# A change to a kernel

A Trainium2 kernel in raw Bass. Each change is traced through the code before it is run; then its result is given, and at the end why.

## The inputs

From the reference program:

~~~python
kernel_name = 'mk_macaron_d1_jaxref_r4_98a085'
_drawn_inputs = setup_inputs
def setup_inputs(seed: int=0):
    np.random.seed(seed)
    _w = jnp.asarray
    def _L0_attn_setup():
        import jax, jax.numpy as jnp
        import numpy as np
        B, T = (4, 512)
        D_MODEL = 256
        N_HEADS = 8
        HEAD_DIM = 64
        KV_LRANK = 64
        def _orthogonalize_per_head(w):
            chunks = w.reshape(N_HEADS, HEAD_DIM, D_MODEL)
            def ns(m):
                A = m @ m.T
                Bm = 1.5 * jnp.eye(HEAD_DIM, dtype=m.dtype) - 0.5 * A
                return Bm @ m
            return jax.vmap(ns)(chunks).reshape(w.shape)
        key = jax.random.key(seed)
        ks = jax.random.split(key, 6)
        def lin(k, out_dim, in_dim):
            bound = 1.0 / np.sqrt(in_dim)
            return jax.random.uniform(k, (out_dim, in_dim), jnp.float32, -bound, bound)
        Wq = _orthogonalize_per_head(lin(ks[0], N_HEADS * HEAD_DIM, D_MODEL))
        return {'x': jax.random.normal(ks[1], (B, T, D_MODEL), jnp.float32), 'Wq': Wq, 'Wkv_down': lin(ks[2], KV_LRANK, D_MODEL), 'Wk_up': lin(ks[3], N_HEADS * HEAD_DIM, KV_LRANK), 'Wv_up': lin(ks[4], N_HEADS * HEAD_DIM, KV_LRANK), 'Wo': lin(ks[5], D_MODEL, N_HEADS * HEAD_DIM)}
    _L0_attn_in = _L0_attn_setup()
    def _L0_ffn_setup():
        import jax, jax.numpy as jnp
        import numpy as np
        B, S, H, I, E = (2, 1024, 256, 128, 8)
        key = jax.random.key(seed)
        ks = jax.random.split(key, 5)
        scale_h = 1.0 / np.sqrt(H)
        scale_i = 1.0 / np.sqrt(I)
        return {'hidden_states': jax.random.normal(ks[0], (B, S, H), dtype=jnp.float32), 'gate_w': jax.random.normal(ks[1], (E, H), dtype=jnp.float32) * scale_h, 'w_gate': jax.random.normal(ks[2], (E, I, H), dtype=jnp.float32) * scale_h, 'w_up': jax.random.normal(ks[3], (E, I, H), dtype=jnp.float32) * scale_h, 'w_down': jax.random.normal(ks[4], (E, H, I), dtype=jnp.float32) * scale_i}
    _L0_ffn_in = _L0_ffn_setup()
    _d = {'L0_attn_x': _L0_attn_in['x'], 'L0_attn_Wq': _L0_attn_in['Wq'], 'L0_attn_Wkv_down': _L0_attn_in['Wkv_down'], 'L0_attn_Wk_up': _L0_attn_in['Wk_up'], 'L0_attn_Wv_up': _L0_attn_in['Wv_up'], 'L0_attn_Wo': _L0_attn_in['Wo'], 'L0_ffn_gate_w': _L0_ffn_in['gate_w'], 'L0_ffn_w_gate': _L0_ffn_in['w_gate'], 'L0_ffn_w_up': _L0_ffn_in['w_up'], 'L0_ffn_w_down': _L0_ffn_in['w_down']}
    _x0 = _d['L0_attn_x']
    _d['L0_attn_x'] = jax.random.normal(jax.random.fold_in(jax.random.key(seed), 1), (4, 1024, 256), dtype=_x0.dtype)
    del _x0
    return _d
def setup_inputs(seed=0):
    import zlib
    import numpy as np
    out = dict(_drawn_inputs(seed))
    spreads = {}
    factors = {'L0_attn_Wq': 3.989,
     'L0_attn_Wkv_down': 4.05,
     'L0_attn_Wk_up': 3.821,
     'L0_attn_Wv_up': 3.5,
     'L0_attn_Wo': 3.448}
    for name, (base, spread) in spreads.items():
        noise = np.random.default_rng([zlib.crc32(name.encode()), seed]).standard_normal(out[name].shape)
        drawn = base * np.exp(spread * noise) if base else spread * noise
        out[name] = jnp.asarray(drawn.astype(out[name].dtype))
    for name, factor in factors.items():
        out[name] = (out[name] * factor).astype(out[name].dtype)
    return out
~~~

## The kernel

This version passes the check below. Parts that the changes do not touch are left out, as marked.

~~~python
from contextlib import ExitStack
import concourse.bass as bass
from concourse import mybir
from concourse.alu_op_type import AluOpType as ALU
ACT = mybir.ActivationFunctionType
F32 = mybir.dt.float32
BF16 = mybir.dt.bfloat16
F32R = mybir.dt.float32r
I32 = mybir.dt.int32
AX_X = mybir.AxisListType.X
ds = bass.ds
P = 128
# ... lines 13 to 15 left out
SEQ = 1024
TOK = BATCH * SEQ
NT = TOK // P
# ... lines 19 to 26 left out
QT = SEQ // P
# ... lines 28 to 30 left out
MAXES = QT * 2
# ... lines 32 to 40 left out
ROW_PAIRS = QT // 2
# ... lines 42 to 44 left out
ROUTE_PAIR = PAIRS - 1
XS = D + 4
SCALE_AT, SHIFT_AT, ID_AT = D, D + 1, D + 2
AHEAD = BATCH // 2 * QT
# ... lines 49 to 58 left out
JOINED = NT // 2
# ... lines 60 to 63 left out
TILES = {"f1": SLOT_TILES, "f2": SLOT_TILES_2}
DONE = {"f1": 0, "f2": SLOT_TILES}
TURN = {"f1a": 1, "f1b": 2, "a": 3, "b": 4}
# ... lines 67 to 75 left out
def build(nc, x_in, gate_t, w_gu, w_dn, w_q, w_k, w_v, w_o_t, w_kvd, out):
    with ExitStack() as ctx:
# ... lines 78 to 80 left out
        def sem(name):
            if name not in sems:
                sems[name] = ctx.enter_context(nc.semaphore(name))
            return sems[name]
# ... lines 85 to 107 left out
        before = sb("before", [P, P])
# ... lines 109 to 113 left out
        st = sb("st", [P, 8, NT])
        slots = sb("slots", [P, NT], I32)
        slot_row = sb("slot_row", [P, NT], I32)
        token_of = sb("token_of", [P, SLOT_TILES], I32)
# ... lines 118 to 126 left out
        tile_experts = sb("tile_experts", [P, (SLOT_TILES_2 + LAG) // RING + 1], I32)
        logits = sb("logits", [P, NT * EXPERTS])
        small = sb("small", [P, 8, EXPERTS])
        small_i = sb("small_i", [P, EXPERTS], I32)
        maxes = sb("maxes", [P, MAXES * 2])
        top_q = sb("top_q", [P, 2 * QT])
        shift_t = sb("shift_t", [QT, 2, P], F32R)
# ... lines 134 to 169 left out
        def row_out(t):
# ... lines 171 to 173 left out
            name, uses = (("in{}_f1", len(range(k % RING, SLOT_TILES, RING))), ("gathered{}", JOINED // RING),
# ... lines 175 to 191 left out
        EXPERT_ROWS = {"f1": (rows_in, rows_t, silu_g, hid, hid_t), "f2": (scaled_2, rows_t_2, silu_g_2, hid_2, hid_t_2)}
# ... lines 193 to 240 left out
            pe.wait_ge(sem("x_loaded0"), 16)
            turn(0)
            turn(1)
            pe.wait_ge(sem("x_loaded1"), 16)
            turn(2)
            turn(3)
            pe.wait_ge(sem("gate_ready"), 1)
            logits_of(0)
            pe.wait_ge(sem("x_loaded2"), 16)
            turn(4)
            logits_of(2)
            turn(5)
            back(0)
            pe_ranks_late(pe, "f1a", AHEAD)
            logits_of(4)
            pe.wait_ge(sem("x_loaded3"), 16)
            turn(6)
            turn(7)
            pe_tokens(pe, 0)
            logits_of(6)
            back(1)
        def act_router(act):
            def copy_rows(n):
                act.wait_ge(sem("logit_rows"), 2 * n + 2)
                nc.scalar.activation(logit_rows[:, n, :], banks[6 + n], ACT.Copy).then_inc(sem("logit_rows_copied"), 1)
            def columns(q):
                for c in range(DC):
                    act.wait_ge(sem("x_turned"), DC * q + c + 1)
                    if q >= 4:
                        act.wait_ge(sem("logit_rows"), (q - 4) // 2 + 1)
                    nc.scalar.activation(x_cols[q % 4][:, c, :], banks[2 * (q % 2) + c], ACT.Copy) \
# ... lines 272 to 278 stand in the diff
            act_exp_top_late(act, "f1a", 0, AHEAD)
            for n in range(AHEAD_PAIRS):
                if n == AHEAD_PAIRS - 1:
                    act_hot_id(act, 0)
                for j in range(2):
                    act_scaled_row(act, 2 * n + j)
# ... lines 285 to 291 stand in the diff
            dve.wait_ge(sem("gate_zeroed"), 1)
            nc.vector.scalar_tensor_tensor(
                gate_c[:, :, 0:EXPERTS], banks[4][:, 0:EXPERTS].unsqueeze(1).to_broadcast([P, DC, EXPERTS]), -1.0 / D,
                gate_w[:, :, :], ALU.mult, ALU.add).then_inc(sem("gate_ready"), 1)
            def stats_of(g):
                dve.wait_ge(sem(f"x_loaded{g}"), 16)
                for t in range(g * NT // LOADS, (g + 1) * NT // LOADS):
                    tile_stats(t, "f1")
            stats_of(0)
            stats_of(1)
            dve_variance(dve, "f1", 0, AHEAD)
            stats_of(2)
            dve_scale(dve, "f1", 0, AHEAD, 0)
            dve.wait_ge(sem("masks"), 3)
            dve_logits(dve, 0)
            dve_one_hot_late(dve, "f1a", 0, AHEAD)
            dve.wait_ge(sem("x_tail"), 2)
            dve_weight_late(dve, "f1a", 0, AHEAD)
            dve_starts_late(dve, "f1a", 0, AHEAD, 0, small[:, 5, :])
            dve.wait_ge(sem("tables"), 3)
            dve_slots_late(dve, "f1a", 0, AHEAD)
            dve_hot_hi(dve, 0)
            dve_hot_lo(dve, 0, 0)
            dve_hot_lo(dve, 0, 1)
            dve_tokens(dve, 0)
            dve_codes_early(dve, "f1", small[:, 5, :])
            stats_of(3)
            dve_variance(dve, "f1", AHEAD, NT)
        link_count = [0]
        def link(ins):
            link_count[0] += 1
            ins.then_inc(sem("dve_link"), 1)
            nc.vector.wait_ge(sem("dve_link"), link_count[0])
        def tile_stats(t, tag):
            nc.vector.bn_stats(stats[:, ds(t, 1), :], x_tile(t)).then_inc(sem(f"stats_{tag}"), 1)
        def dve_stats(dve, tag, t0, t1, part=0):
            dve_variance(dve, tag, t0, t1)
            dve_scale(dve, tag, t0, t1, part)
        def dve_variance(dve, tag, t0, t1):
            dve.wait_ge(sem(f"stats_{tag}"), t1)
            total, diff, var = (st[:, j, t0:t1] for j in range(3))
            half = stats[:, t0:t1, :]
            nc.vector.tensor_tensor(total, half[:, :, 1], half[:, :, 4], ALU.add)
            link(nc.vector.tensor_tensor(diff, half[:, :, 1], half[:, :, 4], ALU.subtract))
            nc.vector.tensor_tensor(var, half[:, :, 2], half[:, :, 5], ALU.add)
# ... lines 337 to 357 stand in the diff
            link(nc.vector.tensor_copy(
                half.rearrange("p (g i e) -> p g i e", g=4, i=GROUP),
                banks[4 + n].rearrange("p (i g w) -> p i g w", i=GROUP, w=QUAD)[:, :, :, 0:EXPERTS]
                .rearrange("p i g w -> p g i w")))
        def dve_hot_hi(dve, h):
            ts = slice(h * AHEAD, (h + 1) * AHEAD)
            at_row, lo, top = st[:, 1, ts], st[:, 2, ts], st[:, 6, ts]
            highs = [P, AHEAD, AHEAD_TILES]
            dve.wait_ge(sem("slots_late"), h + 1)
            link(nc.vector.tensor_scalar(slot_row[:, ts], slots[:, ts], 7, 7, ALU.logical_shift_right,
                                         ALU.logical_shift_left))
            link(nc.vector.tensor_copy(at_row, slot_row[:, ts]))
            nc.vector.tensor_tensor(hot_hi[:, h, :, :], at_row.unsqueeze(2).to_broadcast(highs),
                                    row0[:, 0:AHEAD_TILES].unsqueeze(1).to_broadcast(highs), ALU.is_equal) \
                .then_inc(sem("hot_hi_f1"), 1)
            link(nc.vector.tensor_tensor(lo, top, at_row, ALU.subtract))
            dve.wait_ge(sem("hot_hi_f1"), h + 1)
            nc.vector.tensor_tensor(hot_id[:, h, :, 0, :], hot_hi[:, h, :, :],
                                    count_p[:, 0:AHEAD].unsqueeze(2).to_broadcast(highs), ALU.mult) \
                .then_inc(sem("hot_id_f1"), 1)
        def dve_hot_lo(dve, h, part):
            t0 = h * AHEAD + part * QT
            lows = [P, QT, P]
            nc.vector.tensor_tensor(hot_lo[:, t0:t0 + QT, :], st[:, 2, t0:t0 + QT].unsqueeze(2).to_broadcast(lows),
                                    count_p[:, :].unsqueeze(1).to_broadcast(lows), ALU.is_equal) \
                .then_inc(sem("hot_lo_f1"), 1)
        def dve_tokens(dve, h):
            dve.wait_ge(sem("tokens_f1"), h + 1)
            parts = banks[4 + h][:, 0:2 * AHEAD_TILES].rearrange("p (a h) -> p a h", a=2)
            in_tile, ids = (scratch(SPACE["f1b" if h else "f1a"][1], n * AHEAD_TILES, AHEAD_TILES) for n in range(2))
            link(nc.vector.tensor_copy(in_tile, parts[:, 1, :]))
            link(nc.vector.scalar_tensor_tensor(ids, parts[:, 0, :], float(P), in_tile, ALU.mult, ALU.add))
# ... lines 390 to 392 left out
        SPACE = {"f1a": (arena_a[:, 6144:6544], arena_a[:, 6544:6800]),
                 "f1b": (arena_a[:, 7720:8040], arena_a[:, 6800:7056]),
                 "a": (ps_m[0], ps_m[1]), "b": (arena_a[:, 6144:6464], arena_a[:, 6464:6784])}
        RANKS = {"f1a": banks[6][:, 0:2 * P], "f1b": banks[7][:, 0:2 * P],
                 "a": ps_x[:, 0:2 * P], "b": banks[5][:, 2 * P:HALF]}
        LATE_LOGITS = banks[5][:, 0:2 * P]
        def scratch(bank, at, n, shape=None):
            v = bank[:, at:at + n * (shape or 1)]
            return v.rearrange("p (t e) -> p t e", e=shape) if shape else v
# ... lines 402 to 404 left out
        def down_bank(tag, k):
            return banks[6 + k % 2 if tag == "f2" else 6][:, 0:D]
# ... lines 407 to 409 left out
        def dve_codes_early(dve, tag, ends):
            space = SPACE["a" if tag == "f2" else "f1a"][0]
            kept_ends, cmp_a = scratch(space, 320, EXPERTS), scratch(space, 0, EARLY, EXPERTS)
            code = scratch(space, 352, EARLY_GROUPS)
            padded, digit = tile_digits(EARLY_GROUPS)
            wide = [P, EARLY, EXPERTS]
            if tag == "f2":
# ... lines 417 to 422 left out
            link(nc.vector.tensor_reduce(cnt, cmp_a, AX_X, ALU.add))
            link(nc.vector.tensor_scalar(cnt, cnt, float(EXPERTS - 1), None, ALU.min))
            link(nc.vector.tensor_copy(code, digit(RING + LAG - 1)))
            for j in range(RING + LAG - 2, -1, -1):
                link(nc.vector.scalar_tensor_tensor(code, code, float(EXPERTS), digit(j), ALU.mult, ALU.add))
            nc.vector.tensor_copy(tile_experts[:, 0:EARLY_GROUPS], code).then_inc(sem(f"tile_expert_{tag}"), 1)
        GROUPS_2 = (SLOT_TILES_2 + LAG) // RING + 1
        def dve_counts_late(dve, ends_a, ends_b):
            padded, _ = tile_digits(GROUPS_2)
            cmp_a = arena_a[:, 7168:7168 + SLOT_TILES_2 * EXPERTS].rearrange("p (t e) -> p t e", e=EXPERTS)
            cnt = padded[:, LAG:LAG + SLOT_TILES_2]
            nc.vector.memset(padded[:, 0:LAG], 0.0)
            nc.vector.memset(padded[:, LAG + SLOT_TILES_2:], 0.0)
            for t0, n, ends in ((0, AHEAD_TILES, ends_a), (AHEAD_TILES, LATE_TILES, ends_b)):
                wide = [P, n, EXPERTS]
                link(nc.vector.tensor_tensor(cmp_a[:, t0:t0 + n, :], ends.unsqueeze(1).to_broadcast(wide),
                                             row0[:, 0:n].unsqueeze(2).to_broadcast(wide), ALU.is_le))
            link(nc.vector.tensor_reduce(cnt, cmp_a, AX_X, ALU.add))
            link(nc.vector.tensor_scalar(cnt, cnt, float(EXPERTS - 1), None, ALU.min))
        def dve_codes_late(dve, tag):
            _, digit = tile_digits(GROUPS_2)
            code = arena_a[:, 7700:7700 + GROUPS_2]
            link(nc.vector.tensor_copy(code, digit(RING + LAG - 1)))
            for j in range(RING + LAG - 2, -1, -1):
                link(nc.vector.scalar_tensor_tensor(code, code, float(EXPERTS), digit(j), ALU.mult, ALU.add))
            nc.vector.tensor_copy(tile_experts[:, EARLY_GROUPS:GROUPS_2], code[:, EARLY_GROUPS:]) \
                .then_inc(sem(f"tile_expert_{tag}"), 1)
        def dve_variance_late(dve, g, t0, t1):
            n = t1 - t0
            dve.wait_ge(sem("stats_f2"), t1)
            space = SPACE[g][1]
            kept_half, half = scratch(space, 0, n, 6), stats[:, t0:t1, :]
            total, diff, var = (scratch(space, 144 + j * AHEAD, n) for j in range(3))
            by_side = st[:, 1, t0:t1]
            link(nc.vector.tensor_copy(kept_half, half))
            nc.vector.tensor_tensor(total, kept_half[:, :, 1], half[:, :, 4], ALU.add)
            nc.vector.tensor_tensor(var, kept_half[:, :, 2], half[:, :, 5], ALU.add)
            link(nc.vector.tensor_tensor(diff, kept_half[:, :, 1], half[:, :, 4], ALU.subtract))
            link(nc.vector.tensor_copy(by_side, diff))
# ... lines 462 to 479 stand in the diff
            wide = [P, n, EXPERTS]
            lg = logits[:, t0 * EXPERTS:t1 * EXPERTS].rearrange("p (t e) -> p t e", e=EXPERTS)
            rank, top = scratch(SPACE[g][1], 0, n, EXPERTS), scratch(SPACE[g][1], 128, n)
            which = st[:, 6, t0:t1]
            link(nc.vector.tensor_reduce(top, lg, AX_X, ALU.max))
            nc.vector.tensor_tensor(st[:, 7, t0:t1], top, st[:, 4, t0:t1], ALU.mult).then_inc(sem("top_late"), 1)
            link(nc.vector.tensor_tensor(rank, top.unsqueeze(2).to_broadcast(wide), lg, ALU.is_equal))
            link(nc.vector.tensor_tensor(rank, rank, small[:, 7, :].unsqueeze(1).to_broadcast(wide), ALU.mult))
            link(nc.vector.tensor_reduce(which, rank, AX_X, ALU.max))
            nc.vector.memset(hot_late[:, n, :], 0.0).then_inc(sem("one_hot_late"), 1)
            nc.vector.tensor_tensor(hot_late[:, 0:n, :], rank, which.unsqueeze(2).to_broadcast(wide), ALU.is_equal) \
                .then_inc(sem("one_hot_late"), 1)
        def dve_weight_late(dve, g, t0, t1):
            weight = scratch(SPACE[g][1], 128, t1 - t0)
            dve.wait_ge(sem("exp_top_late"), TURN[g])
            link(nc.vector.tensor_scalar(weight, st[:, 3, t0:t1], 1.0, None, ALU.add))
            link(nc.vector.reciprocal(weight, weight))
            nc.vector.tensor_tensor(x_all[:, t0:t1, SCALE_AT], weight, st[:, 4, t0:t1], ALU.mult) \
                .then_inc(sem("scale_late"), 1)
            nc.vector.tensor_tensor(x_all[:, t0:t1, SHIFT_AT], weight, st[:, 5, t0:t1], ALU.mult) \
                .then_inc(sem("scale_late"), 1)
        def dve_starts_late(dve, g, t0, t1, slot0, ends):
            n = t1 - t0
            space = SPACE[g][0]
            ranks = scratch(space, 0, n + 1, EXPERTS)
            u, v, up = (scratch(space, 264 + j * EXPERTS, EXPERTS) for j in range(3))
            by_side, base = small[:, 0, :], small[:, 1, :]
            dve.wait_ge(sem("scale_late"), 2 * TURN[g])
            dve.wait_ge(sem("ranks_late"), TURN[g])
            nc.vector.tensor_copy(ranks, scratch(RANKS[g], 0, n + 1, EXPERTS)).then_inc(sem("ranks_kept_late"), 1)
            dve.wait_ge(sem("ranks_kept_late"), TURN[g])
            link(nc.vector.tensor_scalar(u, ranks[:, n, :], float(P - 1), None, ALU.add))
            link(nc.vector.tensor_copy(small_i[:, :], u))
            link(nc.vector.tensor_scalar(small_i[:, :], small_i[:, :], 7, 7, ALU.logical_shift_right,
                                         ALU.logical_shift_left))
# ... lines 515 to 517 left out
            while s < EXPERTS:
                link(nc.vector.tensor_copy(by_side, u))
                nc.vector.tensor_copy(v[:, 0:s], u[:, 0:s])
                link(nc.vector.tensor_tensor(v[:, s:EXPERTS], u[:, s:EXPERTS], by_side[:, 0:EXPERTS - s], ALU.add))
# ... lines 522 to 524 left out
            link(nc.vector.scalar_tensor_tensor(base, up, -1.0, ends, ALU.mult, ALU.add))
            if slot0:
                link(nc.vector.tensor_scalar(base, base, float(slot0), None, ALU.add))
        def dve_slots_late(dve, g, t0, t1):
            n = t1 - t0
            space = SPACE[g][0]
            wide = [P, n, EXPERTS]
            ranks, chosen = scratch(space, 0, n + 1, EXPERTS), scratch(space, 136, n, EXPERTS)
            base, top = small[:, 1, :], st[:, 6, t0:t1]
            link(nc.vector.tensor_tensor(chosen, ranks[:, 0:n, :], base.unsqueeze(1).to_broadcast(wide), ALU.add))
            link(nc.vector.tensor_tensor(chosen, chosen, hot_late[:, 0:n, :], ALU.mult))
            link(nc.vector.tensor_reduce(top, chosen, AX_X, ALU.add))
            nc.vector.tensor_copy(slots[:, t0:t1], top).then_inc(sem("slots_late"), 1)
# ... lines 538 to 548 left out
        def act_exp_top_late(act, g, t0, t1):
            act.wait_ge(sem("top_late"), TURN[g])
            nc.scalar.activation(st[:, 3, t0:t1], st[:, 7, t0:t1], ACT.Exp, scale=-1.0) \
                .then_inc(sem("exp_top_late"), 1)
# ... lines 553 to 578 left out
        def dve_back(dve, m):
            dve.wait_ge(sem("back_turned"), m + 1)
            to = logits[:, m * QT * EXPERTS:(m + 1) * QT * EXPERTS]
# ... lines 582 to 584 left out
        def pe_tokens(pe, h):
            pe.wait_ge(sem("hot_id_f1"), 2 * h + 2)
            for i in range(AHEAD):
                if i % QT == 0:
                    pe.wait_ge(sem("hot_lo_f1"), 2 * h + i // QT + 1)
# ... lines 590 to 628 left out
        def pe_fold(pe, p):
            if p == 0:
                pe.wait_ge(sem("raw_loaded"), 96)
                pe.wait_ge(sem("ranks_kept_late"), TURN["f1b"])
# ... lines 633 to 650 left out
        def pe_experts(pe, tag):
            source, turned, _, hidden, hidden_t = EXPERT_ROWS[tag]
            def in_range(t):
                return not isinstance(t, int) or 0 <= t < TILES[tag]
            def turn(t, k):
                if tag == "f1":
# ... lines 657 to 685 left out
            def down(t, k, e):
                pe.wait_ge(sem("hid_t"), t + 1 + DONE[tag])
                if tag == "f1" and t:
                    pe.wait_ge(sem("y_ready_f1"), t)
                if tag == "f2" and t >= 2:
# ... lines 691 to 693 left out
            def tile(t, k, ahead):
# ... lines 695 to 710 left out
                if tag == "f1":
                    inside(t)
            def inside(t):
                if FOLD_AT <= t < FOLD_AT + PAIRS:
                    pe_fold(pe, t - FOLD_AT)
                if t == RANKS_AT:
                    pe_ranks_late(pe, "f1b", AHEAD)
# ... lines 718 to 723 left out
            if tag == "f2":
                pe_ranks_late(pe, "b", NT - AHEAD)
            expert_tiles(pe, tag, tile)
        def act_experts(act, tag):
# ... lines 728 to 745 left out
                act.wait_ge(sem("y_ready_f1"), t + 1)
                act.dma_start(sorted_y[h][row:row + P, :], y_rows[:, k, :]).then_inc(y_sent(t)[0], 16)
            def scale_in(t, k):
                act.wait_ge(sem(f"in{t % LOADING}_f2"), 16 * (loaded_before(t % LOADING) + t // LOADING + 1))
                if old(t, RING):
                    act.wait_ge(sem("in_turned"), t - RING + 1 + DONE["f2"])
                row = row_in(k)
                nc.scalar.activation(scaled_2[:, k % RING, :], row[:, 0:D], ACT.Identity,
                                     bias=row[:, SHIFT_AT:SHIFT_AT + 1],
                                     scale=row[:, SCALE_AT:SCALE_AT + 1]).then_inc(sem("scaled_f2"), 1)
            def copy_hidden(t, k):
                act.wait_ge(sem("hid_turned"), t + 1 + DONE[tag])
                if old(t, 2):
                    act.wait_ge(sem("down"), t - 1 + DONE[tag])
                nc.scalar.activation(hidden_t[:, k % 2, :], HID_BANK, ACT.Copy).then_inc(sem("hid_t"), 1)
            def tile(t, k, ahead):
                if tag == "f1" and FOLD_AT < t <= FOLD_AT + PAIRS:
                    act_fold(act, t - FOLD_AT - 1)
                if in_range(t):
                    silu(t, k)
                if tag == "f1":
                    if in_range(t - LAG):
                        y_out(t - LAG, (k - LAG) % RING)
                    if in_range(t - LAG - 1):
                        store(t - LAG - 1, (k - LAG - 1) % RING)
                    if 1 <= t <= ROUTING:
                        copy_hidden(t - 1, (k - 1) % RING_2)
                    inside(t)
                else:
                    if in_range(t + 3):
                        scale_in(t + 3, (k + 3) % RING_2)
# ... lines 777 to 784 stand in the diff
                        act_scaled_row(act, AHEAD + row)
                if t == TOKENS_AT - 1:
                    act_hot_id(act, 1)
# ... lines 788 to 793 stand in the diff
                act_exp_top_late(act, "b", AHEAD, NT)
                copy_in(0, 0)
                copy_in(1, 1)
            expert_tiles(act, tag, tile)
        def dve_experts(dve, tag):
            _, turned, silu_in, hidden, hidden_t = EXPERT_ROWS[tag]
            def in_range(t):
                return not isinstance(t, int) or 0 <= t < TILES[tag]
            def copy_in(t, k):
                dve.wait_ge(sem("in_turned"), t + 1 + DONE[tag])
                if old(t, 2):
                    dve.wait_ge(sem("gate_up"), t - 1 + DONE[tag])
                nc.vector.tensor_copy(turned[:, k % 2, :], banks[k % 2][:, 0:D]).then_inc(sem("rows"), 1)
            def copy_hidden(t, k):
                dve.wait_ge(sem("hid_turned"), t + 1 + DONE[tag])
                if old(t, 2):
                    dve.wait_ge(sem("down"), t - 1 + DONE[tag])
                nc.vector.tensor_copy(hidden_t[:, k % 2, :], HID_BANK).then_inc(sem("hid_t"), 1)
            def gated(t, k):
                dve.wait_ge(sem("silu"), t + 1 + DONE[tag])
                if old(t, 2):
                    dve.wait_ge(sem("hid_turned"), t - 1 + DONE[tag])
                nc.vector.tensor_tensor(hidden[:, k % 2, :], silu_in[:, k % 2, :], banks[2 + k % 2][:, INNER:2 * INNER],
                                        ALU.mult).then_inc(sem("hid"), 1)
            def finish_row(t, k):
                dve.wait_ge(sem("down"), t + 1 + DONE["f2"])
                row = row_in(k)[:, 0:D]
                nc.vector.scalar_tensor_tensor(row, down_bank(tag, k), 0.5, row, ALU.mult, ALU.add) \
                    .then_inc(sem("y_ready_f2"), 1)
            def tile(t, k, ahead):
                if in_range(t):
# ... lines 825 to 827 left out
                if tag == "f1" and t > ROUTING and in_range(t - 1):
                    copy_hidden(t - 1, (k - 1) % RING_2)
                if tag == "f2" and in_range(t - LAG):
                    finish_row(t - LAG, (k - LAG) % RING_2)
                if tag == "f2":
# ... lines 833 to 835 left out
            def inside(t):
                if t == -2:
                    dve_scale(dve, "f1", AHEAD, NT, 1)
                elif t == -1:
                    dve_logits(dve, 1)
                    dve_one_hot_late(dve, "f1b", AHEAD, NT)
                elif t == 2:
                    dve_weight_late(dve, "f1b", AHEAD, NT)
                elif t == 3:
                    dve_starts_late(dve, "f1b", AHEAD, NT, 0, small[:, 6, :])
                elif t == 4:
                    dve_slots_late(dve, "f1b", AHEAD, NT)
# ... lines 848 to 855 left out
                elif t == TOKENS_AT + 4:
                    dve_codes_late(dve, "f1")
                elif t >= BACK_AT:
                    i = t - BACK_AT
                    for n in range(i * QT // BACK_TILES, (i + 1) * QT // BACK_TILES):
                        dve_gathered(dve, n // RING, n % RING)
            def route_late(t):
                if t == 1:
                    dve_counts_late(dve, small[:, 5, :], small[:, 6, :])
                elif t == 3:
                    dve_codes_late(dve, "f2")
            if tag == "f1":
# ... lines 868 to 875 left out
        def pool_row_out(pool, t):
            rows, row = out.rearrange("b s d -> (b s) d"), row_in(t % RING_2)
            pool.wait_ge(sem("y_ready_f2"), t + 1)
            pool.indirect_dma_start(rows, bass.IndirectOffsetOnAxis(ap=row[:, ID_AT:ID_AT + 1].bitcast(I32), axis=0),
# ... lines 880 to 910 left out
        def pool_gather(pool):
# ... lines 912 to 914 left out
            for t in range(JOINED):
# ... lines 916 to 918 left out
                if t == QT:
# ... lines 920 to 927 left out
        def pool_join(pool, t):
            pool.indirect_dma_start(x_tile(t), None, sorted_y[1][:, :],
                                    bass.IndirectOffsetOnAxis(ap=slots[:, t:t + 1], axis=0), compute_op=ALU.add) \
                .then_inc(sem(f"joined{(t - JOINED) // GROUP}"), 16)
        def dve_gathered(dve, i, k):
            t = RING * i + k
            dve.wait_ge(sem(f"gathered{k}"), 16 * i + 16)
            nc.vector.tensor_tensor(x_tile(t), rows_back[:, k, :], x_tile(t), ALU.add).then_inc(sem("ffn_added"), 1)
            dve.wait_ge(sem("ffn_added"), t + 1)
            tile_stats(t, "att")
        def dve_joined(dve, g):
            dve.wait_ge(sem(f"joined{g}"), 16 * GROUP)
            for t in range(JOINED + g * GROUP, JOINED + (g + 1) * GROUP):
                tile_stats(t, "att")
# ... lines 942 to 966 left out
        def dve_shift(dve, n, u, c):
            dve.wait_ge(sem("max_taken"), n)
            cols = slice(c * QT, (c + 1) * QT)
# ... lines 970 to 974 left out
        def pe_shift(pe, u, c):
            pe.wait_ge(sem("shift_made"), u + 1)
            nc.tensor.transpose(ps_x[0:QT, 0:P], top_q[:, c * QT:(c + 1) * QT], ident[:, :]) \
                .then_inc(sem("shift_turned"), 1)
        def act_shift(act, u, c):
            act.wait_ge(sem("shift_turned"), u + 1)
            nc.scalar.activation(shift_t[:, c, :], ps_x[0:QT, 0:P], ACT.Copy, scale=-1.0) \
                .then_inc(sem("shift_copied"), 1)
        def sp_shift(sp, u, c):
            sp.wait_ge(sem("shift_copied"), u + 1)
            for a in range(2):
                sp.dma_start(shift_row[a * HD:a * HD + 1, c * HALF:(c + 1) * HALF].bitcast(F32),
                             shift_t[a * QT // 2:(a + 1) * QT // 2, c, :].bitcast(F32)) \
                    .then_inc(sem(f"shift_placed{c}"), 16)
        def dve_norm_rows(dve, nb, i):
# ... lines 990 to 992 left out
            for j in range(2):
                t = QT * nb + 2 * i + j
                nc.vector.tensor_scalar(row_pairs[:, i % 2, j * D:(j + 1) * D], x_tile(t), st[:, 4, ds(t, 1)],
                                        st[:, 5, ds(t, 1)], ALU.mult, ALU.add).then_inc(sem("rows_ready"), 1)
        def act_norm_rows(act, nb, i):
            act.wait_ge(sem("rows_turned"), ROW_PAIRS * nb + i - 1)
            for j in range(2):
                t = QT * nb + 2 * i + j
                nc.scalar.activation(row_pairs[:, i % 2, j * D:(j + 1) * D], x_tile(t), ACT.Identity,
                                     bias=st[:, 5, ds(t, 1)], scale=st[:, 4, ds(t, 1)]).then_inc(sem("rows_ready"), 1)
# ... lines 1003 to 1062 left out
        def pe_attention(pe):
# ... lines 1064 to 1091 left out
            def batch(b):
# ... lines 1093 to 1174 left out
                def after_values(p, d):
# ... lines 1176 to 1182 left out
                    if last_batch and (p, d) == (ROUTE_PAIR, 3):
# ... lines 1184 to 1217 left out
                    if d == 5:
# ... lines 1219 to 1225 left out
                        if last_batch and p == ROUTE_PAIR:
# ... lines 1227 to 1258 left out
                def project(t):
                    if t >= 2:
                        pe.wait_ge(sem("att_added"), QT * b + t - 1)
# ... lines 1262 to 1264 left out
                    for p in range(PAIRS):
                        last = nc.tensor.matmul(ps_m[t % 2][:, 0:D], att_o[:, p, t * P:(t + 1) * P], w_vo[:, p, :],
                                                start=(p == 0), stop=(p == PAIRS - 1))
                    last.then_inc(sem("projected"), 1)
                def late_turn(i):
                    pe.wait_ge(sem("att_added"), QT * b + 2 * i + 2)
                    bank = ps_s[i // 2][:, i % 2, :]
                    for c in range(DC):
                        for j in range(2):
                            x = x_all[:, b * QT + 2 * i + j, c * P:(c + 1) * P]
                            last = nc.tensor.transpose(bank[:, (2 * c + j) * P:(2 * c + j + 1) * P], x, ident[:, :])
                    last.then_inc(sem("late_turned"), 1)
                if last_batch:
                    pe.wait_ge(sem("tile_expert_f2"), 1)
                for t in range(QT):
                    if t == 0 and not first_batch and not last_batch:
                        shift_copied(2 * PAIRS * (b + 1))
                        pe_back(pe, b - 1, PAIRS * b)
                    if t == 2:
                        if not first_batch and not last_batch:
                            pe.wait_ge(sem("logits_back"), b)
                        elif not last_batch:
                            shift_copied(2 * PAIRS * (b + 1))
                        den_copied(PAIRS - 1, 0)
                        denominators(PAIRS - 1, 1)
                    project(t)
                    if last_batch and t in (3, 5, 7):
                        late_turn((t - 3) // 2)
                pe.wait_ge(sem("att_added"), QT * b + QT)
                if last_batch:
                    late_turn(PAIRS - 1)
# ... lines 1296 to 1310 stand in the diff
                sent, count = y_sent(t)
                act.wait_ge(sent, count)
            def batch(b):
                first_batch = isinstance(b, int) and b == 0
                last_batch = isinstance(b, int) and b == BATCH - 1
                def pair_at(p, d):
                    if last_batch:
                        return LAST_PAIRS.index((p, d)) if (p, d) in LAST_PAIRS else None
                    return p if d == BLOCKS - 1 and not first_batch else None
                def max_next(p):
                    return not (last_batch and p == PAIRS - 1)
                def queries_next(p):
                    return not (last_batch and p >= PAIRS - 2)
                def exps(p, s):
                    c, kt = s // KT, s % KT
                    n = p * STEPS + s
                    act.wait_ge(sem("scored"), STEP_B * b + n + 1)
                    k = 2 * p + c
                    if kt == 0:
                        if p:
                            act.wait_ge(sem("denoms"), 2 * PAIRS * b + 2 * (p - 1) + c + 1)
                    else:
                        used_sum = kept(k, kt) - PROBS
                        used_val = used_sum // (KT - 1) * KT + used_sum % (KT - 1) + 1
                        if used_sum >= 0:
                            act.wait_ge(sem("summed"), SUM_B * b + used_sum + 1)
                            act.wait_ge(sem("valued"), STEP_B * b + used_val + 1)
                    dst = prob_sum[:, c, :, :] if kt == 0 else prob(k, kt)
                    nc.scalar.activation(dst, ps_s[n % 2][:, :, :], ACT.Exp, scale=SCALE).then_inc(sem("exp_done"), 1)
                def copy_o(p, c):
                    act.wait_ge(sem("valued"), STEP_B * b + p * STEPS + (c + 1) * KT)
# ... lines 1342 to 1357 left out
                        act_shift(act, 2 * (PAIRS * b + p) + 1, 1)
                    if pair_at(p, d) is not None:
                        act_pair_cols(act, PAIRS * (b - 1) + pair_at(p, d), pair_at(p, d))
                def after_values(p, d):
                    if p and d == 0:
                        copy_o(p - 1, 1)
                    if d == BLOCKS // 2:
                        copy_o(p, 0)
                    if not last_batch and d == 0:
                        if p == 0:
                            act_columns(act, b + 1, 0, ps_x[:, :])
                        elif p in (1, 2):
                            act_latents(act, b + 1, p - 1, ps_x[:, :])
                    if not last_batch and p == 0 and d in (1, 2):
                        act_columns(act, b + 1, d + 1, ps_x[:, :])
                    if p and d == 1:
                        copy_denominators(p - 1, 1)
                    if d in QUERY_BLOCKS and queries_next(p):
                        c = QUERY_BLOCKS.index(d)
                        act_queries(act, (p + 2) % PAIRS, c, 2 * PAIRS * b + 2 * (p + 2) + c, ps_x[:, :])
                    if d == 5:
                        copy_denominators(p, 0)
                    if d == 6 and max_next(p):
                        act_shift(act, 2 * (PAIRS * b + p) + 2, 0)
                for p in range(PAIRS):
                    if last_batch and p == PAIRS - 2:
                        act.wait_ge(sem("q_made"), 2 * PAIRS * BATCH)
                        act.dma_start(gu_sb, w_gu).then_inc(sem("experts_loaded_f2"), 16)
                        act.dma_start(dn_sb, w_dn).then_inc(sem("experts_loaded_f2"), 16)
                    for d in range(BLOCKS):
                        before_values(p, d)
# ... lines 1389 to 1409 stand in the diff
            def gathered(t):
                dve_gathered(dve, t // RING, t % RING)
            dve_stats(dve, "att", 0, QT)
            for i in range(ROW_PAIRS):
                dve_norm_rows(dve, 0, i)
                gathered(QT + i)
            for t in range(QT + ROW_PAIRS, JOINED):
                gathered(t)
            dve_variance(dve, "att", QT, JOINED)
            for j in range(2):
                dve_keys(dve, 0, j, banks[4 + j])
            def queries(n):
                dve_queries(dve, n // 2, n % 2, n, banks[FIRST_QUERIES[n]])
            queries(0)
            queries(1)
            for j in range(2):
                dve_latent_rows(dve, 0, j, banks[4 + j])
            for m in range(FIRST_MAXES):
                dve_max(dve, m, m, ps[1 + m % 2])
                if m == 1:
                    dve_scale(dve, "att", QT, JOINED, 1)
                if m in (3, 5):
                    queries(2 + (m - 3) // 2)
                if m == MAXES // 2 - 1:
                    dve_shift(dve, MAXES // 2, 0, 0)
            def batch(b):
                first_batch = isinstance(b, int) and b == 0
                last_batch = isinstance(b, int) and b == BATCH - 1
                def pair_at(p, d):
                    if last_batch:
                        return LAST_PAIRS.index((p, d)) if (p, d) in LAST_PAIRS else None
# ... lines 1441 to 1446 left out
                def invert(p, c, first, n, done):
                    dve.wait_ge(sem("den_copied"), 2 * PAIRS * b + 2 * p + c + 1)
                    inv = denom[:, c, first:first + n]
                    nc.vector.reciprocal(inv, inv).then_inc(sem("inverted"), 1)
                    if done:
                        dve.wait_ge(sem("inverted"), inverses * b + done)
                def normalize(p, c, first, n):
                    dve.wait_ge(sem("o_copied"), 2 * PAIRS * b + 2 * p + c + 1)
                    o = att_o[:, p, c * HALF + first:c * HALF + first + n]
                    nc.vector.tensor_tensor(o, o, denom[:, c, first:first + n], ALU.mult).then_inc(sem("normed"), 1)
# ... lines 1457 to 1465 left out
                for p in range(PAIRS):
                    g = PAIRS * b + p
                    for d in range(BLOCKS):
# ... lines 1469 to 1488 left out
                        if last_batch and p == ROUTE_PAIR:
# ... lines 1490 to 1498 left out
                            elif d == 6:
                                dve_codes_early(dve, "f2", small[:, 5, :])
# ... lines 1501 to 1507 left out
                def add_projected(t):
                    dve.wait_ge(sem("projected"), QT * b + t + 1)
                    x = x_tile(b * QT + t)
                    nc.vector.tensor_tensor(x, x, ps_m[t % 2][:, 0:D], ALU.add).then_inc(sem("att_added"), 1)
                    dve.wait_ge(sem("att_added"), QT * b + t + 1)
                    tile_stats(b * QT + t, "f2")
# ... lines 1514 to 1516 left out
                for t in range(QT):
# ... lines 1518 to 1522 left out
                    if first_batch and t == 3:
                        dve_variance(dve, "att", JOINED, NT)
                    if first_batch and t == 5:
                        dve_scale(dve, "att", JOINED, NT, 2)
# ... lines 1527 to 1529 left out
        def pool_attention(pool):
            def batch(b):
                first_batch = isinstance(b, int) and b == 0
                for p in range(PAIRS):
                    for c in range(2):
                        for kt in range(1, KT):
# ... lines 1536 to 1543 left out
                            if k < 2 * PAIRS - 1 or kt < KT - 1:
                                nc.gpsimd.tensor_tensor(t, t, prob(k, kt).rearrange("p a n -> p (a n)"), ALU.add) \
                                    .then_inc(sem("summed"), 1)
                            a = kept(k, kt)
                            if first_batch and a % 3 == 2 and a // 3 < NT - JOINED:
                                pool_join(pool, JOINED + a // 3)
# ... lines 1550 to 1587 left out
        def _(sp):
# ... lines 1589 to 1598 left out
        def _(pool):
# ... lines 1600 to 1618 left out
            pool.iota(blank[:, ID_AT:ID_AT + 1].bitcast(I32), [[0, 1]], base=NOWHERE, channel_multiplier=0) \
# ... lines 1620 to 1622 left out
            pool.iota(x_all[:, :, ID_AT].bitcast(I32), [[P, NT]], base=0, channel_multiplier=1) \
# ... lines 1624 to 1629 left out
        def _(dve):
            dve_router(dve)
            dve_experts(dve, "f1")
# ... lines 1633 to 1643 left out
            dve_experts(dve, "f2")
        @block.scalar
        def _(act):
# ... lines 1647 to 1659 left out
            act_experts(act, "f1")
            act_attention(act)
            act_experts(act, "f2")
        @block.tensor
        def _(pe):
# ... lines 1665 to 1667 left out
            pe_experts(pe, "f1")
# ... lines 1669 to 1680 left out
            pe_experts(pe, "f2")
# ... lines 1682 to 1709 left out
~~~

## The check

Each version is built for the chip and then run in the instruction-level simulator with its race detector on. The run must end, and the outputs must be finite and agree with the reference within bounds. A version can fail by a data race, a semaphore race, a deadlock, NaN or inf, wrong values, a read of memory that it has not written, or a refusal by the build. The simulator fills memory that was never written with NaN and refuses most reads of bytes that still belong to an earlier tile.

## Change 1, to the kernel above

~~~diff
--- before.py
+++ after.py
@@ -272,7 +272,6 @@
                         .then_inc(sem("x_copied"), 1)
             for q in range(4):
                 columns(q)
-            act_std(act, "f1", 0, AHEAD)
             copy_rows(0)
             columns(4)
             columns(5)
@@ -285,7 +284,6 @@
             columns(6)
             columns(7)
             copy_rows(1)
-            act_std(act, "f1", AHEAD, NT, 1)
         def dve_router(dve):
             dve.wait_ge(sem("gate_sum"), 1)
             dve.wait_ge(sem("consts_loaded"), 48)
@@ -337,21 +335,20 @@
             link(nc.vector.tensor_tensor(diff, diff, diff, ALU.mult))
             link(nc.vector.tensor_scalar(var, var, 1.0 / D, EPS, ALU.mult, ALU.add))
             link(nc.vector.scalar_tensor_tensor(var, diff, 0.25, var, ALU.mult, ALU.add))
-            nc.vector.tensor_copy(diff, var).then_inc(sem(f"var_{tag}"), 1)
+        def seed_root(var, root, inv):
+            link(nc.vector.tensor_scalar(root.bitcast(I32), var.bitcast(I32), 2, 1, ALU.logical_shift_right,
+                                         ALU.logical_shift_left))
+            link(nc.vector.tensor_scalar(inv.bitcast(I32), root.bitcast(I32), -1.0, float(0x5f375a00), ALU.mult, ALU.add))
         def dve_scale(dve, tag, t0, t1, part):
-            total, diff, var, std, inv, shift = (st[:, j, t0:t1] for j in range(6))
-            dve.wait_ge(sem(f"std_{tag}"), part + 1)
-            link(nc.vector.reciprocal(inv, std))
-            link(nc.vector.tensor_tensor(diff, inv, inv, ALU.mult))
-            link(nc.vector.tensor_tensor(diff, diff, var, ALU.mult))
-            link(nc.vector.tensor_scalar(diff, diff, -0.5, 1.5, ALU.mult, ALU.add))
-            link(nc.vector.tensor_tensor(inv, inv, diff, ALU.mult))
+            total, diff, var, root, inv, shift = (st[:, j, t0:t1] for j in range(6))
+            seed_root(var, root, inv)
+            for _ in range(3):
+                link(nc.vector.tensor_tensor(diff, inv, inv, ALU.mult))
+                link(nc.vector.scalar_tensor_tensor(diff, diff, -0.5, var, ALU.mult, ALU.mult))
+                link(nc.vector.scalar_tensor_tensor(inv, diff, 1.5, inv, ALU.add, ALU.mult))
             nc.vector.scalar_tensor_tensor(shift, total, -0.5, inv, ALU.mult, ALU.mult) \
                 .then_inc(sem(f"row_scale_{tag}"), 1)
             dve.wait_ge(sem(f"row_scale_{tag}"), part + 1)
-        def act_std(act, tag, t0=0, t1=NT, part=0):
-            act.wait_ge(sem(f"var_{tag}"), part + 1)
-            nc.scalar.activation(st[:, 3, t0:t1], st[:, 1, t0:t1], ACT.Sqrt).then_inc(sem(f"std_{tag}"), 1)
         def dve_logits(dve, n):
             dve.wait_ge(sem("logit_f1"), n + 1)
             half = logits[:, n * NT * EXPERTS // 2:(n + 1) * NT * EXPERTS // 2]
@@ -462,18 +459,18 @@
             nc.vector.tensor_scalar(var, var, 1.0 / D, EPS, ALU.mult, ALU.add)
             link(nc.vector.tensor_tensor(diff, diff, by_side, ALU.mult))
             link(nc.vector.tensor_copy(by_side, var))
-            nc.vector.scalar_tensor_tensor(by_side, diff, 0.25, by_side, ALU.mult, ALU.add).then_inc(sem("var_f2"), 1)
+            link(nc.vector.scalar_tensor_tensor(by_side, diff, 0.25, by_side, ALU.mult, ALU.add))
         def dve_scale_late(dve, g, t0, t1, part):
             n = t1 - t0
             total, diff = (scratch(SPACE[g][1], 144 + j * AHEAD, n) for j in range(2))
-            var, std, inv, shift = (st[:, j, t0:t1] for j in (1, 3, 4, 5))
-            dve.wait_ge(sem("std_f2"), part + 1)
-            link(nc.vector.reciprocal(inv, std))
-            link(nc.vector.tensor_copy(diff, inv))
-            link(nc.vector.tensor_tensor(diff, diff, inv, ALU.mult))
-            link(nc.vector.tensor_tensor(diff, diff, var, ALU.mult))
-            link(nc.vector.tensor_scalar(diff, diff, -0.5, 1.5, ALU.mult, ALU.add))
-            link(nc.vector.tensor_tensor(inv, diff, inv, ALU.mult))
+            var, root, inv, shift = (st[:, j, t0:t1] for j in (1, 3, 4, 5))
+            seed_root(var, root, inv)
+            for _ in range(3):
+                if g == "a":
+                    link(nc.vector.tensor_copy(diff, inv))
+                link(nc.vector.tensor_tensor(diff, diff if g == "a" else inv, inv, ALU.mult))
+                link(nc.vector.scalar_tensor_tensor(diff, diff, -0.5, var, ALU.mult, ALU.mult))
+                link(nc.vector.scalar_tensor_tensor(inv, diff, 1.5, inv, ALU.add, ALU.mult))
             link(nc.vector.scalar_tensor_tensor(shift, total, -0.5, inv, ALU.mult, ALU.mult))
         def dve_one_hot_late(dve, g, t0, t1):
             n = t1 - t0
@@ -777,8 +774,6 @@
                     if in_range(t - 1):
                         copy_hidden(t - 1, (k - 1) % RING_2)
             def inside(t):
-                if t == 1:
-                    act_exp_top_late(act, "f1b", AHEAD, NT)
                 if ROWS_AT <= t < ROWS_AT + ROWS_TILES:
                     i = t - ROWS_AT
                     for row in range(i * AHEAD // ROWS_TILES, (i + 1) * AHEAD // ROWS_TILES):
@@ -788,6 +783,8 @@
             def copy_in(t, k):
                 act.wait_ge(sem("in_turned"), t + 1 + DONE["f2"])
                 nc.scalar.activation(rows_t_2[:, k % 2, :], banks[k % 2][:, 0:D], ACT.Copy).then_inc(sem("rows"), 1)
+            if tag == "f1":
+                act_exp_top_late(act, "f1b", AHEAD, NT)
             if tag == "f2":
                 for t in range(3):
                     scale_in(t, t)
@@ -1296,15 +1293,12 @@
             for b in range(BATCH):
                 batch(b)
         def act_attention(act):
-            act_std(act, "att", 0, QT)
             for i in range(ROW_PAIRS):
                 act_columns(act, 0, i, banks[i])
             for j in range(2):
                 act_latents(act, 0, j, banks[4 + j])
             for n in range(4):
                 act_queries(act, n // 2, n % 2, n, banks[FIRST_QUERIES[n]])
-                if n == 1:
-                    act_std(act, "att", QT, JOINED, 1)
             act_shift(act, 0, 0)
             act.wait_ge(sem("row_scale_att"), 2)
             for t in range(SLOT_TILES - RING, SLOT_TILES):
@@ -1389,21 +1383,17 @@
                         after_values(p, d)
                         exps(p, 2 * d)
                         exps(p, 2 * d + 1)
-                        if last_batch and (p, d) == (ROUTE_PAIR, 0):
-                            act_std(act, "f2", 0, AHEAD)
                         if last_batch and (p, d) == (ROUTE_PAIR, 3):
                             act_exp_top_late(act, "a", 0, AHEAD)
                 copy_o(PAIRS - 1, 1)
                 copy_denominators(PAIRS - 1, 1)
                 if first_batch:
-                    act_std(act, "att", JOINED, NT, 2)
                     act.wait_ge(sem("row_scale_att"), 3)
                 if last_batch:
                     for i in range(PAIRS):
                         act.wait_ge(sem("late_turned"), i + 1)
                         nc.scalar.activation(late_cols[:, i, :, :].rearrange("p c n -> p (c n)"),
                                              ps_s[i // 2][:, i % 2, :], ACT.Copy).then_inc(sem("late_copied"), 1)
-                    act_std(act, "f2", AHEAD, NT, 1)
             for b in range(BATCH):
                 batch(b)
         def dve_attention(dve):
~~~

### Trace

1. Hunks in order.
 - act_router: both `act_std("f1", ...)` calls go (wait var_f1, write st row 3, increment std_f1).
 - dve_variance: the tail copy into st row 1 with its var increment goes.
 - seed_root is new: I32 views of st rows 2 (or 1), 3 and 4.
 - dve_scale: the std wait, the reciprocal and one Newton step become a seed and three steps; act_std is deleted.
 - dve_variance_late: last op linked instead of raising var_f2. dve_scale_late: seed plus three steps, diff in PSUM for "a", SBUF for "b".
 - act_experts: `act_exp_top_late(act, "f1b", ...)` moves from inside(1) to before the f1 tiles.
 - act_attention: three att calls and two f2 calls of act_std go.

2. Seed arithmetic. For var = 1.0 the bits are 0x3f800000. Right by 2 then left by 1 gives 0x1fc00000, which is bits >> 1 with the low bit cleared. The second instruction is `-1.0 * root + 0x5f375a00` on I32 operands. The Trainium skill says VectorE computes in fp32 and integers are exact only below 2^24. Does the rounding spoil the seed? The constant has nine low zero bits, so it is exact in fp32. Root near 2^29 rounds by at most about 16, and the result near 2^30 by about 32 to 64. Out of a 23-bit mantissa that is about 1e-5 relative, far below the seed's own 3.4% error. The result 0x3f775a00 is about 0.966, positive and finite.

3. Newton steps. `diff = inv*inv`, then `(diff * -0.5) * var`, then `(diff + 1.5) * inv`. This is inv(1.5 - 0.5 var inv^2), the right form. Error 3.4e-2 goes to about 1.7e-3, 4.5e-6, then fp32 rounding. var includes EPS and is positive. A positive row scale does not change which logit of a token is largest, so the routing of the same FFN is not moved by last-bit differences in its row scale.

4. Does var survive? In dve_scale var is st row 2, diff row 1, root row 3, inv row 4. Nothing in the steps writes row 2. Between `dve_variance(dve, "f1", AHEAD, NT)` and inside(-2) no printed op writes row 2 of tiles 16 to 31; dve_hot_lo(0) reads the first half only. For att, the variance at t == 3 and scale at t == 5 have bn_stats between them in the printed lines, which write `stats`. Late form: var is st row 1, written by the now linked instruction. Holds.

5. Same-engine visibility. The skill warns that VectorE's drain does not make a read after write safe. Each of the two seed ops and nine step ops is linked, and the link waits on the running count. The deleted copy was after `link(... var ...)`, so var is complete before the seed reads it. Shift ends with row_scale plus its wait, or a link. No gap.

6. PSUM operands of the "a" scale. diff and total are scratch at 160 and 144 in ps_m[1]; the skill says two PSUM tensor inputs are not allowed. `tensor_tensor(diff, diff, inv)` takes PSUM and SBUF; the next takes diff and var (st); the next diff and inv (st). The final shift takes total from PSUM and inv from SBUF. One PSUM input each. PSUM writes are fp32. For "b" everything is in SBUF, start partition 0 throughout, so `inv, inv` is fine. The bitcasts keep 4-byte elements, and the shift form matches the printed small_i instruction in kind.

7. Row 3 now has DVE writes of root as well as ACT writes of exp. Can they cross? f1a: root in dve_scale is linked, then top_late is raised, then ACT writes row 3 after top_late >= 1. f1b: same with tiles 16 to 31 and top_late >= 2. att root on tiles 0 to 7 follows dve_weight_late, which waited exp_top_late >= 1; tiles 16 to 31 follow the wait for 2. f2 "a" root follows, then exp after TURN 3; "b" after 4. Every crossing is ordered by top_late or exp_top_late.

8. Rows 4 and 5 are read by act_norm_rows. Its guards `row_scale_att` >= 2 and >= 3 stay in the code. Are f2 writes of rows 4 and 5 after those reads once the std wait is gone? Each norm row raises rows_ready, PE turns it, and DVE in the last batch consumes results built on those rows through projected and the score chain. Ordered without std.

9. The moved exp: can ACT block before tile 0 in a cycle? It waits top_late >= 2, raised at DVE inside(-1) after dve_scale at -2 and dve_logits(1). dve_logits waits logit_f1 >= 2, from PE's back(1), fed by ACT's `copy_rows(1)`, earlier on the ACT queue. dve_one_hot_late has no ACT wait. ACT's first f1 output that DVE needs is silu(0), used by gated at tile 0, after -1. Should DVE's copy_in(0) come before inside(-1), it needs in_turned, whose rows come from act_scaled_row calls that are also earlier on ACT. The calling lines for negative t are left out, but no printed dependence closes a loop.

10. Waits lost on ACT. The wait for var_f1 at the router's end ordered ACT behind DVE's router; the top_late >= 2 wait is later in DVE's program, so it covers that. At attention's start ACT now goes straight to act_columns, whose input rows come from dve_norm_rows through PE, later than var_att. At the end of the last batch, late_turned >= PAIRS stands after PE's wait for all att_added, so ACT's f2 scale_in writes follow DVE's attention work except the last stats and scratch. Scratch "b" was still in use after var_f2 before the change too, so var_f2 never guarded it.

11. Waits lost on DVE: std_f1 part 0 and 1, std_att part 0, 1 and 2, std_f2. Each ordered DVE after ACT's act_std. The printed buffers DVE writes next (st, x_all, slots) have their own guards. Longer work in ps_m[1] relies on tile_expert_f2 before PE's `project`, still present. No wait for std or var remains in the printed lines, so no stranded semaphore appears.

12. Weighing. No fault follows from the printed lines. The riskiest new access is the root write into st row 3 next to ACT's exp write there, closed by `act.wait_ge(sem("top_late"), TURN[g])`; the moved exp is closed by top_late being raised at DVE's inside(-1), ahead of any silu wait. The residue is in unprinted lines around the negative tiles and buffer aliases. A pass is forecast.

Verdict before the run: it passes the check (chance of passing: 82 in 100).

### Result

The version passed the check. It also gave the right result on a Trainium2 chip.

## Why change 1 passed

A near version was refused by the build:

~~~text
AssertionError: tensor_tensor: in0 and in1 cannot both be in PSUM; an instruction reads at most one non-scalar input from PSUM (copy one to SBUF first)
  line 1623, in _: dve_attention(dve)
  line 1518, in dve_attention: batch(b)
  line 1483, in batch: dve_scale_late(dve, "a", 0, AHEAD, 0)
  line 471, in dve_scale_late: link(nc.vector.tensor_tensor(diff, guess, guess, ALU.mult))
~~~

From that version to this one:

~~~diff
--- before.py
+++ after.py
@@ -465,11 +465,11 @@
             total, diff = (scratch(SPACE[g][1], 144 + j * AHEAD, n) for j in range(2))
             var, root, inv, shift = (st[:, j, t0:t1] for j in (1, 3, 4, 5))
-            guess = scratch(SPACE[g][1], 144 + 2 * AHEAD, n)
             seed_root(var, root, inv)
-            link(nc.vector.tensor_copy(guess, inv))
-            for n in range(3):
-                link(nc.vector.tensor_tensor(diff, guess, guess, ALU.mult))
+            for _ in range(3):
+                if g == "a":
+                    link(nc.vector.tensor_copy(diff, inv))
+                link(nc.vector.tensor_tensor(diff, diff if g == "a" else inv, inv, ALU.mult))
                 link(nc.vector.scalar_tensor_tensor(diff, diff, -0.5, var, ALU.mult, ALU.mult))
-                link(nc.vector.scalar_tensor_tensor(inv if n == 2 else guess, diff, 1.5, guess, ALU.add, ALU.mult))
+                link(nc.vector.scalar_tensor_tensor(inv, diff, 1.5, inv, ALU.add, ALU.mult))
             link(nc.vector.scalar_tensor_tensor(shift, total, -0.5, inv, ALU.mult, ALU.mult))
         def dve_one_hot_late(dve, g, t0, t1):
~~~

The riskiest place is `dve_scale_late` for group "a". `SPACE` puts its scratch in `ps_m[1]`, while `inv`, `root` and `var` are slices of `st`, in SBUF. The rule, from the message and the PSUM page, is that one Vector instruction reads at most one non-scalar input from PSUM.

The near version kept a third scratch tile `guess` in the same space and squared it: `tensor_tensor(diff, guess, guess, ALU.mult)`. Both inputs lay in PSUM, and the build refused exactly that instruction, called with "a".

Here the estimate stays in `inv`. `tensor_tensor(diff, diff if g == "a" else inv, inv, ALU.mult)` takes one PSUM copy and one SBUF operand. The next two instructions pair `diff` with `var` and `diff` with `inv`; the final shift pairs `total` with `inv`. That is one PSUM input each.

The seed is also sound. `float(0x5f375a00)` is a multiple of 128, hence exact in fp32. The rounding of the shifted bits is at most tens of units out of a 23-bit mantissa, and three Newton steps remove the roughly 3.4% seed error. Row 3 of `st`, now the root's home, stays ordered against the Exp write by `act.wait_ge(sem("top_late"), TURN[g])`, and the root is linked before `top_late` rises.

The trace in hindsight. The forecast was right. Step 6 decided it: it placed `total` and `diff` at 144 and 160 in `ps_m[1]` (AHEAD is 16) and found one PSUM input in each instruction, the rule on which the near version failed. Steps 2, 3 and 7 closed the seed's rounding, the convergence and the row 3 crossing; their numbers recount correctly. Step 9 rested partly on the left-out lines that call the negative tiles, and step 8 on a chain through left-out attention lines. The pass settles for the checker that the moved Exp does not deadlock and that no removed wait was needed there; the chip run gave the right result too, but does not prove every ordering.

To carry over. When a per-row computation moves between engines and its scratch may be in PSUM for one group only, list the memory of both tensor inputs of each Vector instruction for every group. A square of a PSUM temporary is already two PSUM inputs.
